# A change to a kernel

A Trainium2 kernel in Tile. Each change is traced through the code before it is run; then its result is given, and at the end why.

## The inputs

From the reference program:

~~~python
kernel_name = 'mk_prb_d2_jaxref_r4_85ad11'
~~~

The reference program's inputs, by name, type and shape:

~~~text
L0_attn_encodings: float32 [8, 1024, 256]
L0_attn_attn_W: float32 [256, 768]
L0_attn_attn_b: float32 [768]
L0_attn_out_W: float32 [256, 256]
L0_attn_out_b: float32 [256]
L0_ffn_router_w: float32 [256, 8]
L0_ffn_router_b: float32 [8]
L0_ffn_expert_w: float32 [8, 256, 256]
L0_ffn_expert_b: float32 [8, 256]
L1_attn_W1: float32 [512, 256]
L1_attn_b1: float32 [512]
L1_attn_W2: float32 [256, 512]
L1_attn_b2: float32 [256]
L1_attn_Wq: float32 [256, 256]
L1_attn_Wk: float32 [256, 256]
L1_attn_Wv: float32 [256, 256]
L1_attn_Wo: float32 [256, 256]
L1_ffn_W_exp: float32 [256, 1024]
L1_ffn_b_exp: float32 [1024]
L1_ffn_up_weights: float32 [10, 512, 2, 2]
L1_ffn_up_bias: float32 [1024]
L1_ffn_down_weights: float32 [10, 512, 2, 2]
L1_ffn_W_con: float32 [1024, 256]
L1_ffn_b_con: float32 [256]
L1_ffn_down_bias: float32 [256]
~~~

## The kernel

This version passes the check below. Parts that the changes do not touch are left out, as marked.

~~~python
import math
from collections import deque
from contextlib import ExitStack
import concourse.bass as bass
import concourse.tile as tile
from concourse import mybir
from concourse._compat import with_exitstack
F32 = mybir.dt.float32
U32 = mybir.dt.uint32
AF = mybir.ActivationFunctionType
ALU = mybir.AluOpType
AX = mybir.AxisListType
NB = 8
NTOK = 1024
D = 256
P = 128
NT = NTOK // P
NH = 16
NE = 8
DH = 1024
NST = 10
LN_EPS = 1e-5
EPS = 1e-6
MASKED = -10000.0
C_ID, C_NEG, C_TRI, C_CLAMP, C_CNT, C_DESC, C_ETA, C_KONE, C_MINE = (
    0, 128, 256, 384, 392, 400, 408, 410, 412,
)
C_UPTO, C_STEP, C_SLOT, C_ROW, C_END = 414, 478, 486, 502, 503
NS = NT + NE - 1
# ... lines 30 to 45 stand in the diff
    def piece(self, lane):
        task = lane[0]
        got = next(task.gen, None)
        self.holder = None
        if got is None:
# ... lines 51 to 58 stand in the diff
        return got
    def release(self):
        while self.holder is not None:
# ... lines 62 to 78 stand in the diff
            self.lent, self.spare = self.spare and self.holder is not None, False
            count += got > 0.0
            spent += got
        return budget - spent
    def rate(self):
        most, cost = 0.0, 0.0
        for task in sorted((t for x in self.lanes for t in x), key=lambda t: t.due):
            cost += max(task.cost, 0.0)
# ... lines 87 to 101 stand in the diff
                return
            self.release()
            moved = 0.0
# ... lines 105 to 111 stand in the diff
                        self.release()
        raise AssertionError(f"{late[0][0].gen} waits for what comes later")
class Ring:
    def __init__(self, n):
        self.n, self.users = n, []
    def has(self, count=1):
# ... lines 118 to 126 stand in the diff
def two_layers(ctx: ExitStack, tc: tile.TileContext, a: dict, out: bass.AP):
    nc = tc.nc
    PE, DVE, ACT, POOL, SP = nc.tensor, nc.vector, nc.scalar, nc.gpsimd, nc.sync
    const = ctx.enter_context(tc.tile_pool(name="const", bufs=1))
    work = ctx.enter_context(tc.tile_pool(name="work", bufs=2))
    small = ctx.enter_context(tc.tile_pool(name="small", bufs=2))
    ps_sc = ctx.enter_context(tc.tile_pool(name="ps_sc", bufs=3, space=bass.MemoryType.PSUM))
    ps_av = ctx.enter_context(tc.tile_pool(name="ps_av", bufs=1, space=bass.MemoryType.PSUM))
    ps_ms = ctx.enter_context(tc.tile_pool(name="ps_ms", bufs=1, space=bass.MemoryType.PSUM))
# ... lines 136 to 142 stand in the diff
        turn[0] += 1
        if alone[0] and turn[0] % 4 or fill.spare:
            return pair_bank(name)[:, 0, :]
        return ps_ms.tile([P, 512], F32, tag="ms", name=name)
    def load(name, shape, src):
        t = const.tile(shape, F32, tag=name, name=name)
# ... lines 149 to 152 left out
    def load_x(b):
        t = work.tile([P, NT, D], F32, tag="x", name=f"x_{b}", bufs=3)
# ... lines 155 to 159 left out
    tri = cst[:, C_TRI : C_TRI + P]
    clamp = cst[:, C_CLAMP : C_CLAMP + NT]
    count = cst[:, C_CNT : C_CNT + NT]
# ... lines 163 to 171 left out
    xs = {0: load_x(0)}
# ... lines 173 to 176 left out
    streamed = Ring(2)
    def stream(name):
        return work.tile([P, 2048], F32, tag="wst", name=name)
    xs[1], xs[2] = load_x(1), load_x(2)
# ... lines 181 to 195 left out
    mixed_d = tc.dram_tile([NS * P, D], F32, name="mixed_d")
    ones = const.tile([P, P], F32, tag="ones", name="ones")
    POOL.memset(ones, 1.0)
    half = const.tile([P, NT], F32, tag="half", name="half")
    POOL.memset(half, 0.5)
    nhalf = const.tile([P, NT], F32, tag="nhalf", name="nhalf")
    POOL.memset(nhalf, -0.5)
    masked = const.tile([P, 1], F32, tag="masked", name="masked")
    POOL.memset(masked, MASKED)
    all_vals = []
    for i in range(2):
        t = const.tile([P, NT, 8, 3, 16], F32, tag=f"vals{i}", name=f"vals{i}")
        POOL.memset(t[:, :, :, 1, :], 1.0)
        all_vals.append(t)
    negmax, negmax_h = [], []
    for par in range(2):
        t = const.tile([P, 4, P], F32, tag=f"negmax{par}", name=f"negmax{par}")
        POOL.memset(t, 0.0)
        negmax.append(t)
        negmax_h.append(t.rearrange("p t (h r) -> p t h r", r=32)[:, :, :, free_row[par]])
    zero = work.tile([P, NS * D // 2], F32, tag="h", name="zero")
    POOL.memset(zero, 0.0)
    slots = sorted_d[:, :].rearrange("(p j) d -> p (j d)", p=P)
    for i in range(2):
        SP.dma_start(slots[:, i * NS * D // 2 : (i + 1) * NS * D // 2], zero)
    downb = small.tile([P, D], F32, tag="bf", name="downb", bufs=3)
    SP.dma_start(downb, a["downb"].partition_broadcast(P))
    POOL.tensor_tensor(conb, conb, downb, ALU.add)
    FULL = 855.0
# ... lines 225 to 228 left out
    def stats(x, t, st, mv):
        DVE.bn_stats(st[:, t, :], x[:, t, :])
        DVE.bn_aggr(mv[:, t, :], st[:, t, :])
    def layernorm(x, xn, n, mv=None):
        if mv is None:
            st, mv = new_stats(n)
# ... lines 235 to 252 stand in the diff
                for i in range(4):
                    PE.transpose(
                        ps[:, i * P : (i + 1) * P], src[:, 4 * h + i, c * P : (c + 1) * P], ident
                    )
                copy = DVE.tensor_copy if c == 0 else ACT.copy
                copy(dst[:, c, h * 512 : (h + 1) * 512], ps)
                yield 4 * MOVE
    def project(ps, w, cols, rhs, h, both=(0, 1)):
        for c in both:
            PE.matmul(
# ... lines 263 to 265 left out
    def both(tag, n):
        return [
            work.tile([P, NTOK], F32, tag=f"{tag}{par}", name=f"{tag}{par}_{n}", bufs=1 + par)
            for par in range(2)
        ]
    class Attention:
# ... lines 272 to 275 left out
        def begin(self, g):
            n = self.n
            self.mm[g] = small.tile([P, NT, 4, 2], F32, tag="mm", name=f"mm_{n}_{g}", bufs=3)
            if self.causal:
                POOL.memset(self.mm[g][:, 0:4, :, 1], -3.0e38)
                self.e[g] = small.tile([P, NT, 4], F32, tag="e", name=f"e_{n}_{g}", bufs=3)
        def first(self, g):
            items = []
            for t in range(NT):
                top = (t + 1) * P if self.causal else NTOK
# ... lines 286 to 290 left out
        def max_step(self, g, t, k, w, pr):
            qT, kT, mm = self.q[g], self.k[g], self.mm[g]
            sc = pair_bank(f"mx_{self.n}_{g}_{t}_{k}_{pr}")
            for j in range(2):
                r = 32 * (2 * pr + j)
                PE.matmul(
# ... lines 297 to 305 left out
        def maxima(self, g, h):
# ... lines 307 to 317 left out
            DVE.tensor_scalar(neg, mx, -1.0, None, ALU.mult)
            ACT.activation(e, mx, AF.Exp, bias=masked, scale=-0.25)
            DVE.tensor_scalar(e, e, 1.0, None, ALU.min)
        def put_max(self, g, h):
            ps = pair_bank(f"nm_{self.n}_{g}_{h}")[:, 0, :]
            for i in range(4):
                PE.transpose(ps[:, i * P : (i + 1) * P], negmax[g % 2][:, i, :], ident)
            q = self.q[g][:, h * 512 : (h + 1) * 512]
            DVE.tensor_tensor(q, ps, q, ALU.add)
        def exp_step(self, g, h, kt, pr):
# ... lines 328 to 330 left out
            for j in range(2):
                r = 32 * (2 * pr + j)
                PE.matmul(
# ... lines 334 to 336 left out
            p = work.tile(
                [P, 2, 512], F32, tag="p", name=f"p_{self.n}_{g}_{h}_{kt}_{pr}", bufs=4
            )
            ACT.activation(p[:, :, c0:], sc[:, :, c0:], AF.Exp, scale=0.25)
            if self.causal and kt >= 4 * h:
                POOL.affine_select(
# ... lines 343 to 348 left out
        def last(self, h):
            return 4 * h + 3 if self.causal else NT - 1
        def weigh(self, g, h, av, kt, p2):
            c0, odd = self.skip(h, kt), g % 2
            for i in range(4):
                PE.matmul(
# ... lines 355 to 359 left out
                    start=(kt == 0), stop=(kt == self.last(h)),
                )
        def norm_out(self, g, h, av):
            u = work.tile([P, 512], F32, tag="u", name=f"u_{self.n}_{g}_{h}", bufs=1)
            ACT.copy(u, av)
            return u
        def norm(self, g, h, u):
            n, odd = self.n, g % 2
            if g == 0:
                self.on[h] = work.tile([P, 4, D], F32, tag="on", name=f"on_{n}_{h}")
            ps = pair_bank(f"ut_{n}_{g}_{h}")[:, 0, :]
            for i in range(4):
                PE.transpose(ps[:, i * P : (i + 1) * P], u[:, i * P : (i + 1) * P], ident)
# ... lines 373 to 379 left out
            if self.causal:
                eh = self.e[g][:, 4 * h : 4 * h + 4, :]
                es = work.tile([P, 4, 4, 16], F32, tag="es", name=f"es_{n}_{g}_{h}", bufs=1)
                POOL.tensor_tensor(
                    es, mine_of(self.later[:, 4 * h : 4 * h + 4, :]),
                    eh.unsqueeze(3).to_broadcast([P, 4, 4, 16]), ALU.mult,
                )
                ec = small.tile([P, 4, 4], F32, tag="ec", name=f"ec_{n}_{g}_{h}")
                POOL.tensor_tensor(
                    ec, eh, count[:, 4 * h : 4 * h + 4].unsqueeze(2).to_broadcast([P, 4, 4]),
                    ALU.mult,
# ... lines 391 to 396 left out
            DVE.tensor_tensor(
                mine_of(self.on[h]), num, rc.unsqueeze(3).to_broadcast([P, 4, 4, 16]), ALU.mult
            )
        def outputs(self, h):
            self.oT = work.tile([P, 2, 512], F32, tag="oT", name=f"oT_{self.n}_{h}", bufs=1)
            for c in range(2):
                ps = bank(f"ot_{self.n}_{h}_{c}")
                for i in range(4):
                    PE.transpose(
                        ps[:, i * P : (i + 1) * P], self.on[h][:, i, c * P : (c + 1) * P], ident
                    )
                copy = DVE.tensor_copy if c == 0 else ACT.copy
                copy(self.oT[:, c, :], ps)
                yield 4 * MOVE
    def add_to_all(x, bias):
# ... lines 412 to 418 stand in the diff
        if bias is None:
            DVE.tensor_copy(dst, src)
        else:
# ... lines 422 to 433 stand in the diff
        yield from layernorm(x, xn, n)
        yield from in_xT0.take()
        xT = work.tile([P, 2, NTOK], F32, tag="xT0", name=f"xT_{n}", bufs=1)
        yield from transposed(xn, xT, n)
        xT0[b] = xT
        xn0[b] = xn, slot
# ... lines 440 to 448 stand in the diff
                PE.matmul(
                    ps[:, : D + NE], xT[:, c, t * P : (t + 1) * P], wvr0[:, c, :],
                    start=(c == 0), stop=(c == 1),
                )
            put_values(att.vals, t, ps, bvr0)
            DVE.tensor_tensor(logits[:, t, :], ps[:, D : D + NE], bvr0[:, D:], ALU.add)
            yield FULL
        shape = [P, NT, NE]
        top = small.tile([P, NT], F32, tag="top", name=f"top_{n}")
        hot = small.tile(shape, F32, tag="hot", name=f"hot_{n}")
        gate = small.tile([P, NT], F32, tag="gate", name=f"gate_{n}")
        DVE.tensor_reduce(top, logits, AX.X, ALU.max)
        top_b = top.unsqueeze(2).to_broadcast(shape)
# ... lines 462 to 479 stand in the diff
        rank = small.tile(shape, F32, tag="rank", name=f"rank_{n}", bufs=1)
        tot = small.tile(shape, F32, tag="tot", name=f"tot_{n}", bufs=1)
        of_e = small.tile([P, 3, NE], F32, tag="of_e", name=f"of_e_{n}", bufs=1)
        num, end, base = of_e[:, 0], of_e[:, 1], of_e[:, 2]
        ps = bank(f"rank_{n}")
        PE.matmul(ps[:, : NT * NE], tri, hot, start=True, stop=True)
        PE.matmul(ps[:, P : P + NT * NE], ones, hot, start=True, stop=True)
        psv = ps[:, : 2 * P].rearrange("p (i f) -> p i f", i=2)[:, :, : NT * NE]
        DVE.tensor_copy(rank, psv[:, 0].rearrange("p (t e) -> p t e", e=NE))
        DVE.tensor_copy(tot, psv[:, 1].rearrange("p (t e) -> p t e", e=NE))
        yield 2 * MOVE
# ... lines 491 to 497 stand in the diff
            sq, tot[:, 0].unsqueeze(2).to_broadcast(square),
            tiles_from.unsqueeze(1).to_broadcast(square), ALU.is_gt,
        )
        DVE.tensor_reduce(num, sq, AX.X, ALU.add)
# ... lines 502 to 508 stand in the diff
        DVE.tensor_tensor(rank, rank, hot, ALU.mult)
        top = small.tile([P, NT], F32, tag="top", name=f"pos_{n}")
# ... lines 511 to 517 stand in the diff
            wide, end.unsqueeze(1).to_broadcast(shape), slot_no.unsqueeze(2).to_broadcast(shape),
            ALU.is_le,
        )
        ex = small.tile([P, NS], F32, tag="ex", name=f"ex_{n}", bufs=1)
        DVE.tensor_reduce(ex, wide, AX.X, ALU.add)
# ... lines 523 to 529 stand in the diff
            POOL.indirect_dma_start(
                sorted_d[:, :], bass.IndirectOffsetOnAxis(ap=slot_of[:, t : t + 1], axis=0),
# ... lines 532 to 538 stand in the diff
    def later0(att):
        n = att.n
        slot = None
        if att.b:
            slot = yield from second.take()
            later = work.tile([P, NT, D], F32, tag="second", name=f"later_{n}", bufs=1)
# ... lines 545 to 565 stand in the diff
        n, xT = att.n, xT0[att.b]
        q, k = both("qT", f"{n}_{c}"), both("kT", f"{n}_{c}")
        for par in range(2):
            att.q[2 * c + par], att.k[2 * c + par] = q[par], k[par]
        for h in range(2):
            cols = slice(h * 512, (h + 1) * 512)
            ps = bank(f"q_{n}_{c}_{h}")
            project(ps, wqk0, c * P, xT, h)
            for par in range(2):
                DVE.tensor_scalar(
                    q[par][:, cols], ps, mine[:, par : par + 1], bqk0[:, 0, c, par : par + 1],
                    ALU.mult, ALU.add,
                )
            yield 2 * FULL
            ps = bank(f"k_{n}_{c}_{h}")
# ... lines 581 to 583 left out
                    k[par][:, cols], ps, AF.Identity, bias=bqk0[:, 1, c, par : par + 1],
                    scale=mine[:, par : par + 1],
                )
            yield 2 * FULL
        if c == 1:
# ... lines 589 to 596 stand in the diff
            if s < NS:
                SP.dma_start(halves[:, s % 2, 3 * D :], sorted_d[s * P : (s + 1) * P, :])
                POOL.indirect_dma_start(
# ... lines 600 to 609 stand in the diff
            ps = bank(f"e_{b}_{s}")
            if s:
                w, tok = halves[:, (s - 1) % 2, : 3 * D], halves[:, (s - 1) % 2, 3 * D :]
                for c in range(2):
                    PE.matmul(
# ... lines 615 to 617 left out
            if s < NS:
                was = work.tile([P, D], F32, tag="gT", name=f"et_{b}_{s}")
                for c in range(2):
                    o = D + c * P
                    PE.transpose(
# ... lines 623 to 625 left out
            if s:
                DVE.tensor_tensor(tok, ps[:, :D], w[:, 2 * D :], ALU.add)
                SP.dma_start(mixed_d[(s - 1) * P : s * P, :], tok)
                fetch(s + 1)
            if s == NS - 1:
# ... lines 631 to 662 stand in the diff
                t = 4 * h + i
                ps = bank(f"y_{n}_{t}")
                for c in range(2):
                    PE.matmul(
                        ps[:, :D], att.oT[:, c, i * P : (i + 1) * P], outw[:, c, :],
                        start=(c == 0), stop=(c == 1),
                    )
                DVE.tensor_tensor(x[:, t, :], ps[:, :D], x[:, t, :], ALU.add)
                stats(x, t, *sums)
                yield FULL
        mean_of[b] = sums[1]
        if att.slot is not None:
            second.free(att.slot)
    def butterfly(w, bias, own, other, stages, n, on):
        def scaled(c, s):
            t = small.tile([P, D], F32, tag="bf", name=f"bf_{n}_{s}_{c}", bufs=3)
            if on is ACT:
                ACT.activation(t, w[:, c, :], AF.Copy, scale=own[:, s, c : c + 1])
            else:
                POOL.tensor_scalar(t, w[:, c, :], own[:, s, c : c + 1], None, ALU.mult)
            return t
        for s in stages:
            partner = None
            if bias is not None:
                partner = small.tile([P, 8], F32, tag="bfb", name=f"bfb_{n}_{s}")
            if s < 7:
                st = 1 << s
                swap = small.tile([P, P], F32, tag=f"swap_{n}", name=f"swap_{n}_{s}", bufs=1)
                to = swap.rearrange("p (b e r) -> p b e r", e=2, r=st)
                of = ident.rearrange("p (b e r) -> p b e r", e=2, r=st)
                for i in range(2):
                    POOL.tensor_copy(to[:, :, i, :], of[:, :, 1 - i, :])
                yield Later(1)
                for c in range(0, 8, 2):
                    ps = bank(f"bf_{n}_{s}_{c}")
                    PE.matmul(ps, swap, w[:, c : c + 2, :], start=True, stop=True)
                    for i in range(2):
                        t = scaled(c + i, s)
                        DVE.scalar_tensor_tensor(
                            w[:, c + i, :], ps[:, i * D : (i + 1) * D],
                            other[:, s, c + i : c + i + 1], t, ALU.mult, ALU.add,
                        )
                    yield FULL
                if bias is not None:
                    ps = bank(f"bfb_{n}_{s}")
                    PE.matmul(ps[:, :8], swap, bias, start=True, stop=True)
                    DVE.tensor_copy(partner, ps[:, :8])
            else:
                st = 1 << (s - 7)
                for c in range(8):
# ... lines 713 to 716 left out
                    DVE.scalar_tensor_tensor(
                        tc_, w[:, d, :], other[:, s, c : c + 1], tc_, ALU.mult, ALU.add
                    )
                    DVE.scalar_tensor_tensor(
                        w[:, d, :], w[:, c, :], other[:, s, d : d + 1], td, ALU.mult, ALU.add
                    )
                    POOL.tensor_copy(w[:, c, :], tc_)
                    yield Later(1)
                if bias is not None:
# ... lines 726 to 729 left out
            if bias is not None:
                DVE.tensor_tensor(partner, partner, other[:, s, :], ALU.mult)
                DVE.tensor_tensor(bias, bias, own[:, s, :], ALU.mult)
                DVE.tensor_tensor(bias, bias, partner, ALU.add)
    def fold_up():
        wx = work.tile([P, 8, D], F32, tag="xT1", name="wx", bufs=1)
        SP.dma_start(wx, chunks(a["wexpt"]))
        yield Later(4)
        yield from butterfly(wx, bexp, coef[:, 0], coef[:, 1], range(NST), "up", POOL)
        DVE.tensor_tensor(bexp, bexp, upb, ALU.add)
        wexp = work.tile([P, 4, 512], F32, tag="gm", name="wexp", bufs=1)
        for dc in range(2):
            for h in range(2):
                ps = bank(f"wx_{dc}_{h}")
                for i in range(4):
                    PE.transpose(
                        ps[:, i * P : (i + 1) * P], wx[:, 4 * h + i, dc * P : (dc + 1) * P], ident
                    )
                ACT.copy(wexp[:, 2 * dc + h], ps)
                yield 4 * MOVE
        SP.dma_start(wexp_d, wexp.rearrange("p c f -> p (c f)"))
        folded.append(0)
    def fold_down():
        wcon = work.tile([P, 8, D], F32, tag="vT", name="wcon", bufs=1)
        SP.dma_start(wcon, chunks(a["wcon"]))
        yield Later(4)
        stages = range(NST - 1, -1, -1)
        yield from butterfly(wcon, None, coef[:, 2], coef[:, 3], stages, "dn", ACT)
        SP.dma_start(wcon_d, wcon.rearrange("p c f -> p (c f)"))
        folded.append(1)
    xT1, vT1, gm1, mean_of = {}, {}, {}, {}
    folded = []
    def root(name, src, n):
        t = small.tile([P, NT], F32, tag=name, name=f"{name}_{n}")
        POOL.tensor_tensor(t, src, half, ALU.pow)
        return t
    def clipped(y, n):
        ss = small.tile([P, NT], F32, tag="ss", name=f"ss_{n}")
        for t in range(NT):
            DVE.tensor_scalar(y[:, t, :], y[:, t, :], 8.0, -8.0, ALU.min, ALU.max)
# ... lines 770 to 786 stand in the diff
        yield from layernorm(x, xn, n, mean_of[b])
        yield from in_xT1.take(1, 2)
        xT = work.tile([P, 2, NTOK], F32, tag="xT1", name=f"xT_{n}", bufs=1)
        yield from transposed(xn, xT, n)
        xT1[b] = xT
        yield from add_to_all(x, conb)
        ss, y0 = yield from clipped(xn, n)
# ... lines 794 to 799 left out
        DVE.tensor_scalar(zz, z, -1.0, None, ALU.add)
        DVE.tensor_scalar(t0, z, 1.0, None, ALU.add)
        DVE.tensor_tensor(zz, zz, t0, ALU.mult)
        zr = root("zr", zz, n)
        DVE.tensor_tensor(t0, d0, d0, ALU.mult)
# ... lines 805 to 823 stand in the diff
        vT1[b] = vT
# ... lines 825 to 830 stand in the diff
                PE.matmul(
                    ps[:, :D], vT[:, c, t * P : (t + 1) * P], wv1[:, c, :],
                    start=(c == 0), stop=(c == 1),
                )
            put_values(att.vals, t, ps)
            yield FULL
# ... lines 837 to 845 stand in the diff
        w2t = w12[:, 1024:].rearrange("p (c f) -> p c f", c=4)
# ... lines 847 to 856 stand in the diff
                ps = bank(f"h1_{n}_{h}_{k}")
                project(ps, w1t, k * P, xT, h, (0,))
                yield Part(FULL)
# ... lines 860 to 865 stand in the diff
                    PE.matmul(
                        ps, w2t[:, m, c * P : (c + 1) * P], hT[:, m, :],
                        start=(m == 0), stop=(m == 3),
                    )
                    if m < 3:
                        yield Part(FULL)
                g = gm[:, c, h * 512 : (h + 1) * 512]
                ACT.activation(g, ps, AF.Tanh, bias=b2[:, c : c + 1])
                DVE.tensor_scalar(g, g, 0.1, eta[:, c : c + 1], ALU.mult, ALU.add)
                yield FULL
        gm1[b] = gm
        streamed.free(slot)
        in_xT1.free(b)
    def project1(att, c):
        n, b = att.n, att.b
        vT, gm = vT1[b], gm1[b]
# ... lines 882 to 884 left out
        for h in range(2):
            cols = slice(h * 512, (h + 1) * 512)
            ps = bank(f"q_{n}_{c}_{h}")
            project(ps, wqk1, c * P, vT, h)
            for par in range(2):
                DVE.scalar_tensor_tensor(
                    q[par][:, cols], ps, mine[:, par : par + 1], gm[:, c, cols],
                    ALU.mult, ALU.mult,
                )
            yield 2 * FULL
            ps = bank(f"k_{n}_{c}_{h}")
# ... lines 896 to 899 left out
                    scale=mine[:, par : par + 1],
                )
            yield 2 * FULL
        if c == 1:
            in_vT.free(b)
# ... lines 905 to 916 stand in the diff
        for h in range(2):
            hT = [
                work.tile([P, 4, 512], F32, tag="h", name=f"f_{b}_{h}_{i}") for i in range(2)
            ]
            was, alone[0] = alone[0], True
            for k in range(8):
                ps = bank(f"f_{b}_{h}_{k}")
                project(ps, wexp, k * P, xT, h)
                ACT.activation(hT[k // 4][:, k % 4, :], ps, AF.Gelu, bias=bexp[:, k : k + 1])
            alone[0] = was
            yield 1.0
            for i in range(4):
                t = 4 * h + i
                ps = bank(f"w_{b}_{t}")
                for k in range(8):
                    PE.matmul(
                        ps[:, :D], hT[k // 4][:, k % 4, i * P : (i + 1) * P], wcon[:, k, :],
                        start=(k == 0), stop=(k == 7),
                    )
                    if k % 2 and k < 7:
                        yield Part(FULL)
# ... lines 938 to 949 stand in the diff
                ps = bank(f"o_{n}_{h}_{i}")
                for c in range(2):
                    PE.matmul(
                        ps[:, :D], att.oT[:, c, i * P : (i + 1) * P], wo1[:, c, :],
                        start=(c == 0), stop=(c == 1),
                    )
                ACT.activation(o[:, 4 * h + i, :], ps[:, :D], AF.Copy, scale=0.1)
                yield FULL
        att.o = o
    def add1(att):
        x, o = xs[att.b], att.o
        _, o0 = yield from clipped(o, att.n)
# ... lines 962 to 965 left out
        first.free(att.slot)
# ... lines 967 to 969 left out
    atts = [
        Attention(f"{'ab'[layer]}{b}", b, layer == 0, all_vals[i % 2])
        for i, (layer, b) in enumerate(order)
    ]
    at = {key: att for key, att in zip(order, atts)}
    groups = [(att, g) for att in atts for g in range(4)]
    starts = [0]
    for att, g in groups:
        starts.append(starts[-1] + sum(att.last(h) + 1 for h in range(2)))
    def store_and_load(b):
        if b >= 0:
            SP.dma_start(out[b].rearrange("(t p) d -> p t d", p=P), xs.pop(b))
        if b + 3 < NB:
            xs[b + 3] = load_x(b + 3)
        yield Later(1)
    def begin_attention(i):
        layer, b = order[i]
        s = starts[4 * i : 4 * i + 5]
        if i == len(atts) - 2:
# ... lines 989 to 999 stand in the diff
            fill.add(1, route0(at[0, 0]), 1, s[1])
            fill.add(1, prepare0(at[0, 1]), 4 * FULL, s[3])
# ... lines 1002 to 1019 stand in the diff
            if b + 1 < NB:
                fill.add(0, prepare1(at[1, b + 1]), 8 * FULL, s[3], 0, 24)
                fill.add(3, metric1(at[1, b + 1]), 32 * FULL, s[4] + 8 if b + 2 < NB else s[3])
            if b + 2 < NB:
                fill.add(1, gates0(at[0, b + 2]), 8 * FULL, s[1] + 4, s[0] + 2, 12)
# ... lines 1025 to 1034 stand in the diff
        def __init__(self, i, h):
            self.i, self.h = i, h
            self.att, self.g = groups[i]
            self.due = 2 * (starts[i] + h * (self.att.last(0) + 1)) - 3
            mine = [x for x in self.att.first(self.g) if x[0] // 4 == h]
            self.items = {pr: deque(x for x in mine if x[3] == pr) for pr in range(2)}
# ... lines 1041 to 1045 left out
    open_to, now = 0, 0
# ... lines 1047 to 1049 left out
    def first_pass(pr):
# ... lines 1051 to 1055 left out
        if not half.left():
            half.att.maxima(half.g, half.h)
            to_put.append((now, halves.popleft()))
    def weigh(att, g, h, kt, pair):
# ... lines 1060 to 1062 left out
        if kt == att.last(h):
            return att, g, h, att.norm_out(g, h, att.av)
        return None
    def quota():
        most, left = 0.0, 0
        for half in halves:
            if half.i >= open_to:
                break
            left += half.left()
            most = max(most, left / max(1, half.due - now))
        return min(2, math.ceil(most))
    def put(until):
        while to_put and to_put[0][0] < until:
            half = to_put.popleft()[1]
            half.att.put_max(half.g, half.h)
    for task in (prepare0(at[0, 0]), gates0(at[0, 0]), later0(at[0, 0]), rows_of(0)):
        for _ in task:
            pass
    open_to = 2
    begin_attention(0)
    while halves[0].i == 0:
# ... lines 1084 to 1086 left out
        put(now)
        now += 1
    put(now + 1)
    alone[0] = False
    now = 0
    held = turned = urgent = None
    for i, (att, g) in enumerate(groups):
        if i and g == 0:
            begin_attention(i // 4)
        if i % 2 and i + 1 < len(groups):
            urgent = rows_of(i + 1)
        for h in range(2):
            while halves and (halves[0].i, halves[0].h) <= (i, h):
                first_pass(1)
# ... lines 1101 to 1106 stand in the diff
                pair = []
                for pr in range(2):
                    pair.append(att.exp_step(g, h, kt, pr))
                    for j in range(quota()):
                        first_pass(1 - pr if j == 0 else pr)
                    if pr == 0 and held is not None:
                        turned = weigh(*held)
                    elif turned is not None:
                        turned[0].norm(*turned[1:])
                        turned = None
                    put(now - 1)
                    if urgent is not None:
                        fill.release()
                        cost = next(urgent, None)
                        if cost is None:
                            urgent, open_to = None, i + 3
                            fill.debt = max(fill.debt, -FULL)
                        else:
                            fill.debt -= cost
                    if urgent is None:
                        fill.advance(pr == 1, 1 - att.skip(h, kt) / 512)
                    now += 1
# ... lines 1129 to 1131 left out
    fill.step += 1000000
    fill.finish_due()
    alone[0] = True
    for task in (finish1(att), add1(att), store_and_load(att.b)):
        for _ in task:
            pass
def _constants(np):
# ... lines 1139 to 1143 left out
    masked = NTOK - 1 - (np.arange(NT)[None, :] * P + p[:, None])
# ... lines 1145 to 1149 left out
    c[:, C_UPTO : C_UPTO + NE * NE] = np.tri(NE).reshape(-1)
# ... lines 1151 to 1158 left out
def _layout(np, i):
    f = lambda name: np.asarray(i[name])
    def pairs(w):
        own, fwd, bwd = (np.zeros((NST, DH), np.float32) for _ in range(3))
        for s in range(NST):
            v = w[s].reshape(-1, 1 << s, 2, 2)
            to = lambda p, q: np.stack([p, q], axis=1).reshape(DH)
            own[s] = to(v[:, :, 0, 0], v[:, :, 1, 1])
            fwd[s] = to(v[:, :, 0, 1], v[:, :, 1, 0])
            bwd[s] = to(v[:, :, 1, 0], v[:, :, 0, 1])
        return own, fwd, bwd
# ... lines 1170 to 1180 left out
    up, upf, _ = pairs(f("L1_ffn_up_weights"))
    dn, _, dnb = pairs(f("L1_ffn_down_weights"))
    arrays = {
        "x": f("L0_attn_encodings"),
        "consts": _constants(np),
        "wqk0": np.concatenate([q0, k0], axis=1),
        "bqk0": bqk,
        "wvr0": np.concatenate([v0, f("L0_ffn_router_w")], axis=1),
        "bvr0": np.concatenate([bv0, f("L0_ffn_router_b")]),
        "ew": np.concatenate(
            [
                f("L0_ffn_expert_w").reshape(NE, 2, P, D).transpose(0, 2, 1, 3).reshape(NE * P, 2 * D),
                np.repeat(f("L0_ffn_expert_b"), P, axis=0),
            ],
            axis=1,
# ... lines 1196 to 1205 left out
        "wqk1": np.concatenate([f("L1_attn_Wq").T, f("L1_attn_Wk").T], axis=1),
# ... lines 1207 to 1212 left out
        "wcon": f("L1_ffn_W_con"),
    }
    return {k: np.ascontiguousarray(v) for k, v in arrays.items()}
def kernel(**inputs):
    import numpy as np
    import concourse.bacc as bacc
    from concourse.bass_utils import run_bass_kernel_spmd
# ... lines 1220 to 1228 left out
    out = nc.dram_tensor("out", (NB, NTOK, D), F32, kind="ExternalOutput").ap()
# ... lines 1230 to 1233 left out
~~~

## The check

Each version is built for the chip and then run in the instruction-level simulator with its race detector on. The run must end, and the outputs must be finite and agree with the reference within bounds. A version can fail by a data race, a semaphore race, a deadlock, NaN or inf, wrong values, a read of memory that it has not written, or a refusal by the build. The simulator fills memory that was never written with NaN and refuses most reads of bytes that still belong to an earlier tile. Tile gives a tile its slot at its first write; tiles of one tag take their slots in the order in which the code first writes them, while other ready work may be reordered; a deadlock over slots is found when the kernel is built. The race detector takes semaphore waits and drains, with what follows from them, as order. Queue order serves between TensorE's matmuls and transposes, except in the row-tile case below; on another engine it does not order a compute instruction's write after an earlier compute instruction's read, whatever the distance. It also counts as data races, when nothing orders them, two engines on one PSUM bank and 32-partition quadrant, reads included; two matmuls from different row tiles of one tiling mode into one bank and quadrant; and two Pool instructions in which different Q7 cores both read or both write the same 16 partitions, the cores being counted from each operand's start partition. A wait on an engine's compute instruction covers its earlier compute instructions. Most reads of SBUF or PSUM bytes last written under another tensor's name are refused, padding included.

## Change 1, to the kernel above

~~~diff
--- before.py
+++ after.py
@@ -30,16 +30,20 @@
 class Later:
     def __init__(self, steps):
         self.steps = steps
+class Rest(Later):
+    pass
 class Part:
     def __init__(self, cost):
         self.cost = cost
 class Task:
     def __init__(self, gen, cost, due, after=0, lead=0):
         self.gen, self.cost, self.due, self.ready = gen, cost, due, after
+        self.light = True
         self.rank = due - lead
 class Fill:
     def __init__(self, lanes, share):
         self.lanes, self.step, self.debt = [deque() for _ in range(lanes)], 0, 0.0
+        self.now = 0.0
         self.share, self.holder, self.spare, self.lent = share, None, False, False
     def add(self, lane, *task):
         self.lanes[lane].append(Task(*task))
@@ -51,8 +55,10 @@
             lane.popleft()
             return 0.0
         if isinstance(got, Later):
-            task.ready = self.step + got.steps
+            task.ready = self.now + got.steps
+            task.light = isinstance(got, Rest)
             return 0.0
+        task.light = False
         if isinstance(got, Part):
             self.holder, got = lane, got.cost
         task.cost -= got
@@ -62,17 +68,19 @@
             self.debt -= self.piece(self.holder)
         self.lent = False
     def spend(self, budget, least):
-        spent, count = 0.0, 0
+        spent, count, got = 0.0, 0, 0.0
         while spent < max(budget, least):
             if self.holder is not None:
+                if count and budget - spent < 400.0:
+                    break
                 spent += self.piece(self.holder)
                 self.lent = self.lent and self.holder is not None
                 count = 1
                 continue
-            ready = [x for x in self.lanes if x and x[0].ready <= self.step]
+            ready = [x for x in self.lanes if x and x[0].ready <= self.now]
             if not ready:
                 return min(budget - spent, 0.0)
-            if count and budget - spent < 400.0:
+            if count and budget - spent < 400.0 or count > 1 and got < 600.0:
                 break
             self.spare = count % 2 == 1
             got = self.piece(min(ready, key=lambda x: x[0].rank))
@@ -87,15 +95,23 @@
             most = max(most, cost / max(1, task.due - self.step))
         return most
     def advance(self, last, size):
+        self.now = self.step + 0.5 * last
+        if self.holder is None:
+            self.idle_engines()
         if last:
-            self.debt += max(self.share * size, self.rate())
+            self.debt = max(self.debt + self.share * size, self.rate())
             self.debt = self.spend(self.debt, 500.0 * (self.debt > -2500.0))
             return
         if self.lent:
             self.release()
         if self.debt > 800.0 and self.holder is not None:
             self.debt = self.spend(self.debt, 0.0)
+    def idle_engines(self):
+        for lane in self.lanes:
+            if lane and lane[0].light and lane[0].ready <= self.now:
+                self.piece(lane)
     def finish_due(self):
+        stuck = 0
         for _ in range(100000):
             late = [x for x in self.lanes if any(t.due <= self.step for t in x)]
             if not late:
@@ -105,7 +121,8 @@
             for x in late:
                 moved += self.piece(x)
                 self.release()
-            if not moved:
+            stuck = 0 if moved else stuck + 1
+            if stuck > 20:
                 for x in self.lanes:
                     if x and x not in late:
                         self.piece(x)
@@ -118,9 +135,15 @@
         return not any(self.users[: max(0, len(self.users) + count - self.n)])
     def take(self, count=1, users=1):
         while not self.has(count):
-            yield Later(1)
+            yield Rest(0.5)
         self.users += [users] * count
         return len(self.users) - count
+    def claim(self):
+        self.users.append(1)
+        return len(self.users) - 1
+    def wait(self, i):
+        while any(self.users[: max(0, i + 1 - self.n)]):
+            yield Rest(0.5)
     def free(self, i):
         self.users[i] -= 1
 @with_exitstack
@@ -136,7 +159,7 @@
     ctx.enter_context(tc.manual_schedule())
     alone = [True]
     turn = [0]
-    fill = Fill(5, 1000.0)
+    fill = Fill(6, 700.0)
     def pair_bank(name):
         return ps_sc.tile([P, 2, 512], F32, tag="sc", name=name)
     def bank(name):
@@ -235,18 +258,19 @@
             for t in range(NT):
                 stats(x, t, st, mv)
                 if t % 2:
-                    yield Later(1)
+                    yield Rest(0.5)
         rs = small.tile([P, NT], F32, tag="rs", name=f"rs_{n}")
         DVE.tensor_scalar_add(rs, mv[:, :, 1], LN_EPS)
         POOL.tensor_tensor(rs, rs, nhalf, ALU.pow)
-        yield Later(1)
+        yield Rest(0.5)
         for t in range(NT):
             DVE.tensor_scalar(
                 xn[:, t, :], x[:, t, :], mv[:, t, 0:1], rs[:, t : t + 1], ALU.subtract, ALU.mult
             )
             if t % 2:
-                yield Later(1 + t // 7)
+                yield Rest(0.5) if t < NT - 1 else Later(2)
     def transposed(src, dst, n):
+        yield Later(0)
         for h in range(2):
             for c in range(2):
                 ps = bank(f"tp_{n}_{h}_{c}")
@@ -412,7 +436,7 @@
         for t in range(NT):
             POOL.tensor_tensor(x[:, t, :], x[:, t, :], bias, ALU.add)
             if t % 2:
-                yield Later(1)
+                yield Rest(0.5)
     def put_values(vals, t, ps, bias=None):
         dst = vals[:, t, :, 0:3:2, :]
         src = ps[:, :D].rearrange("p (q e d) -> p q e d", e=2, d=16)
@@ -422,12 +446,12 @@
             bv = bias[:, :D].rearrange("p (q e d) -> p q e d", e=2, d=16)
             DVE.tensor_tensor(dst, src, bv, ALU.add)
     xT0, xn0, gates_of, route_of = {}, {}, {}, {}
-    first, second, mixed = Ring(1), Ring(1), set()
+    first, second, sent, mixed = Ring(1), Ring(1), set(), set()
     in_xT0, in_xT1, in_vT, in_gm, in_sorted = Ring(1), Ring(1), Ring(1), Ring(1), Ring(1)
     def prepare0(att):
         b, n = att.b, att.n
         while b not in xs:
-            yield Later(1)
+            yield Rest(0.5)
         x = xs[b]
         slot = yield from first.take()
         xn = work.tile([P, NT, D], F32, tag="first", name=f"xn_{n}", bufs=1)
@@ -440,9 +464,10 @@
     def gates0(att):
         b, n = att.b, att.n
         while b not in xT0:
-            yield Later(1)
+            yield Rest(0.5)
         xT = xT0[b]
         logits = small.tile([P, NT, NE], F32, tag="lg", name=f"lg_{n}", bufs=1)
+        yield Later(0)
         for t in range(NT):
             ps = bank(f"v_{n}_{t}")
             for c in range(2):
@@ -462,18 +487,18 @@
         DVE.tensor_tensor(hot, logits, top_b, ALU.is_equal)
         DVE.tensor_tensor(logits, logits, top_b, ALU.subtract)
         ACT.activation(logits, logits, AF.Exp)
-        yield Later(1)
+        yield Rest(0.5)
         DVE.tensor_reduce(gate, logits, AX.X, ALU.add)
         DVE.reciprocal(gate, gate)
         DVE.tensor_tensor(hot, hot, desc.unsqueeze(1).to_broadcast(shape), ALU.mult)
         DVE.tensor_reduce(top, hot, AX.X, ALU.max)
-        yield Later(1)
+        yield Rest(0.5)
         DVE.tensor_tensor(hot, hot, top.unsqueeze(2).to_broadcast(shape), ALU.is_equal)
         gates_of[b] = hot, gate
     def route0(att):
         b, n = att.b, att.n
         while b not in gates_of:
-            yield Later(1)
+            yield Rest(0.5)
         yield Later(1)
         hot, gate = gates_of[b]
         shape = [P, NT, NE]
@@ -491,7 +516,7 @@
         for t in range(NT - 2, -1, -1):
             POOL.tensor_tensor(rank[:, t], rank[:, t], tot[:, t + 1], ALU.add)
             POOL.tensor_tensor(tot[:, t], tot[:, t], tot[:, t + 1], ALU.add)
-        yield Later(1)
+        yield Rest(0.5)
         square = [P, NE, NE]
         sq = work.tile(square, F32, tag="es", name=f"sq_{n}", bufs=1)
         DVE.tensor_tensor(
@@ -502,7 +527,7 @@
         DVE.tensor_tensor(sq, upto, num.unsqueeze(1).to_broadcast(square), ALU.mult)
         DVE.tensor_reduce(end, sq, AX.X, ALU.add)
         DVE.tensor_tensor(base, end, num, ALU.subtract)
-        yield Later(1)
+        yield Rest(0.5)
         DVE.scalar_tensor_tensor(
             rank, base.unsqueeze(1).to_broadcast(shape), float(P), rank, ALU.mult, ALU.add
         )
@@ -511,7 +536,7 @@
         DVE.tensor_reduce(top, rank, AX.X, ALU.add)
         slot_of = small.tile([P, NT], U32, tag="slot", name=f"slot_{n}")
         DVE.tensor_copy(slot_of, top)
-        yield Later(1)
+        yield Rest(0.5)
         shape = [P, NS, NE]
         wide = work.tile(shape, F32, tag="es", name=f"wide_{n}", bufs=1)
         DVE.tensor_tensor(
@@ -523,7 +548,7 @@
         DVE.tensor_scalar(ex, ex, float(NE - 1), float(P), ALU.min, ALU.mult)
         rows = small.tile([P, NS], U32, tag="rows", name=f"rows_{n}")
         DVE.tensor_scalar(rows, ex, row, None, ALU.add)
-        yield Later(1)
+        yield Rest(0.5)
         xn, held = xn0.pop(b)
         yield from in_sorted.take()
         for t in range(NT):
@@ -532,7 +557,7 @@
                 xn[:, t, :], None,
             )
             if t % 2:
-                yield Later(1)
+                yield Rest(0.5)
         first.free(held)
         route_of[b] = slot_of, rows, gate
         yield from add_to_all(xs[b], outb)
@@ -545,21 +570,22 @@
         else:
             later = work.tile([P, NT, D], F32, tag="h", name=f"later_{n}")
         att.slot = slot
-        rest = None
+        yield Later(0)
+        rest = new = None
         for t in range(NT - 1, -1, -1):
-            ps = bank(f"later_{n}_{t}")
             own = att.vals[:, t, :, 0:3:2, :]
-            PE.matmul(ps[:, :D], tri, own, start=True, stop=(rest is None))
-            if rest is not None:
-                PE.matmul(ps[:, :D], ones, rest, start=False, stop=True)
-            ACT.copy(later[:, t, :], ps[:, :D])
             if t:
                 new = small.tile([P, 8, 2, 16], F32, tag="rest", name=f"rest_{n}_{t}")
                 if rest is None:
                     POOL.tensor_copy(new, own)
                 else:
                     POOL.tensor_tensor(new, rest, own, ALU.add)
-                rest = new
+            ps = bank(f"later_{n}_{t}")
+            PE.matmul(ps[:, :D], tri, own, start=True, stop=(rest is None))
+            if rest is not None:
+                PE.matmul(ps[:, :D], ones, rest, start=False, stop=True)
+            ACT.copy(later[:, t, :], ps[:, :D])
+            rest = new
             yield FULL
         att.later = later
     def project0(att, c):
@@ -589,8 +615,8 @@
             in_xT0.free(att.b)
     def experts(b):
         while b not in route_of:
-            yield Later(1)
-        slot_of, rows, gate = route_of[b]
+            yield Rest(0.5)
+        rows = route_of[b][1]
         slot = yield from streamed.take()
         halves = stream(f"ew_{b}").rearrange("p (i f) -> p i f", i=2)
         def fetch(s):
@@ -600,10 +626,9 @@
                     halves[:, s % 2, : 3 * D], None, a["ew"],
                     bass.IndirectOffsetOnAxis(ap=rows[:, s : s + 1], axis=0),
                 )
-        yield Later(1)
         fetch(0)
         fetch(1)
-        yield Later(1)
+        yield Later(2)
         was = None
         for s in range(NS + 1):
             yield Later(2)
@@ -631,32 +656,33 @@
                 in_sorted.free(b)
             yield FULL * (s > 0) + 2 * MOVE * (s < NS)
         streamed.free(slot)
-        slot = yield from streamed.take()
-        back = stream(f"back_{b}").rearrange("p (t d) -> p t d", d=D)
-        yield Later(2)
-        for t in range(NT):
-            POOL.indirect_dma_start(
-                back[:, t], None, mixed_d[:, :],
-                bass.IndirectOffsetOnAxis(ap=slot_of[:, t : t + 1], axis=0),
-            )
-            if t % 2:
-                yield Later(1)
-        yield Later(1)
-        x = xs[b]
-        for t in range(NT):
-            DVE.scalar_tensor_tensor(
-                x[:, t, :], back[:, t], gate[:, t : t + 1], x[:, t, :], ALU.mult, ALU.add
-            )
-            if t % 2:
-                yield Later(1)
-        streamed.free(slot)
+        sent.add(b)
+    def collect(b):
+        while b not in sent:
+            yield Rest(0.5)
+        slot_of, _, gate = route_of[b]
+        x, back = xs[b], {}
+        for t in range(NT + 1):
+            if t < NT:
+                back[t] = work.tile([P, D], F32, tag="gT", name=f"back_{b}_{t}")
+                POOL.indirect_dma_start(
+                    back[t], None, mixed_d[:, :],
+                    bass.IndirectOffsetOnAxis(ap=slot_of[:, t : t + 1], axis=0),
+                )
+            if t:
+                DVE.scalar_tensor_tensor(
+                    x[:, t - 1, :], back.pop(t - 1), gate[:, t - 1 : t], x[:, t - 1, :],
+                    ALU.mult, ALU.add,
+                )
+            yield Rest(2)
         mixed.add(b)
     def finish0(att):
         b, n = att.b, att.n
         x = xs[b]
         while b not in mixed:
-            yield Later(1)
+            yield Rest(0.5)
         sums = new_stats(f"b{b}")
+        yield Later(0)
         for h in range(2):
             yield from att.outputs(h)
             for i in range(4):
@@ -770,17 +796,17 @@
             junk = small.tile([P, D], F32, tag="bf", name=f"junk_{n}_{t}", bufs=3)[:, 1:]
             ACT.activation(junk, y[:, t, 1:], AF.Square, accum_out=ss[:, t : t + 1])
             if t % 2:
-                yield Later(1)
+                yield Rest(0.5)
         y0 = small.tile([P, NT], F32, tag="y0", name=f"y0_{n}")
         DVE.tensor_scalar(y0, ss, 1.0, EPS, ALU.add, ALU.add)
         y0 = root("y0r", y0, n)
-        yield Later(1)
+        yield Rest(0.5)
         return ss, y0
     def prepare1(att):
         b, n = att.b, att.n
         x = xs[b]
         while len(folded) < 2 or b not in mean_of:
-            yield Later(1)
+            yield Rest(0.5)
         ring, tag = (second, "second") if b else (first, "first")
         slot = yield from ring.take()
         xn = work.tile([P, NT, D], F32, tag=tag, name=f"xn_{n}", bufs=1)
@@ -805,19 +831,19 @@
         DVE.tensor_tensor(t0, ss, t0, ALU.subtract)
         DVE.tensor_scalar(t0, t0, EPS, None, ALU.max)
         dn = root("dn", t0, n)
-        yield Later(1)
+        yield Rest(0.5)
         DVE.tensor_tensor(z, z, zr, ALU.add)
         ACT.activation(z, z, AF.Ln)
         DVE.tensor_scalar(dn, dn, EPS, None, ALU.add)
         DVE.reciprocal(dn, dn)
-        yield Later(1)
+        yield Rest(0.5)
         DVE.tensor_scalar(z, z, 1e-3, None, ALU.max)
         DVE.tensor_tensor(z, z, dn, ALU.mult)
         DVE.tensor_copy(xn[:, :, 0], d0)
         for t in range(NT):
             DVE.tensor_scalar(xn[:, t, :], xn[:, t, :], z[:, t : t + 1], None, ALU.mult)
             if t % 2:
-                yield Later(1)
+                yield Rest(0.5)
         yield from in_vT.take(1, 2)
         vT = work.tile([P, 2, NTOK], F32, tag="vT", name=f"vT_{n}", bufs=1)
         yield from transposed(xn, vT, f"v{n}")
@@ -825,6 +851,7 @@
         ring.free(slot)
     def values1(att):
         n, vT = att.n, vT1[att.b]
+        yield Later(0)
         for t in range(NT):
             ps = bank(f"v_{n}_{t}")
             for c in range(2):
@@ -837,9 +864,6 @@
         in_vT.free(att.b)
     def metric1(att):
         b, n = att.b, att.n
-        while b not in xT1:
-            yield Later(1)
-        yield from in_gm.take()
         slot = yield from streamed.take()
         w12 = stream(f"w12_{b}")
         w1t = w12[:, :1024].rearrange("p (c f) -> p c f", c=2)
@@ -847,10 +871,12 @@
         SP.dma_start(w1t, chunks(a["w1t"]))
         SP.dma_start(w2t, chunks(a["w2t"]))
         yield Later(3)
+        while b not in xT1:
+            yield Later(1)
         xT = xT1[b]
         if b == 0:
             DVE.tensor_tensor(b1, b1, w1c, ALU.subtract)
-        gm = work.tile([P, 2, NTOK], F32, tag="gm", name=f"gm_{n}", bufs=1)
+        gm = None
         for h in range(2):
             hT = work.tile([P, 4, 512], F32, tag="h", name=f"hT_{n}_{h}")
             for k in range(4):
@@ -860,6 +886,10 @@
                 project(ps, w1t, k * P, xT, h, (1,))
                 ACT.activation(hT[:, k, :], ps, AF.Tanh, bias=b1[:, k : k + 1])
                 yield FULL
+            if gm is None:
+                yield from in_gm.take()
+                gm = work.tile([P, 2, NTOK], F32, tag="gm", name=f"gm_{n}", bufs=1)
+                yield Later(0)
             for c in range(2):
                 ps = bank(f"g_{n}_{c}_{h}")
                 for m in range(4):
@@ -905,12 +935,15 @@
             in_gm.free(b)
     def butterflies(b):
         while b not in xT1:
-            yield Later(1)
-        slot = yield from streamed.take(2)
-        wexp, wcon = stream(f"wexp_{b}"), stream(f"wcon_{b}")
+            yield Rest(0.5)
+        slot = yield from streamed.take()
+        slot_c = streamed.claim()
+        wexp = stream(f"wexp_{b}")
         SP.dma_start(wexp, wexp_d)
+        wexp = wexp.rearrange("p (c f) -> p c f", c=2)
+        yield from streamed.wait(slot_c)
+        wcon = stream(f"wcon_{b}")
         SP.dma_start(wcon, wcon_d)
-        wexp = wexp.rearrange("p (c f) -> p c f", c=2)
         wcon = wcon.rearrange("p (c f) -> p c f", c=8)
         yield Later(3)
         x, xT = xs[b], xT1[b]
@@ -938,12 +971,13 @@
                 DVE.tensor_tensor(x[:, t, :], ps[:, :D], x[:, t, :], ALU.add)
                 yield FULL
         streamed.free(slot)
-        streamed.free(slot + 1)
+        streamed.free(slot_c)
         in_xT1.free(b)
     def finish1(att):
         b, n = att.b, att.n
         att.slot = yield from first.take()
         o = work.tile([P, NT, D], F32, tag="first", name=f"o_{n}", bufs=1)
+        yield Later(0)
         for h in range(2):
             yield from att.outputs(h)
             for i in range(4):
@@ -989,11 +1023,11 @@
             fill.share /= 2
         if i:
             prev = atts[i - 1]
-            soon = s[0] + (7 if layer else 4)
+            soon = s[0] + (12 if layer else 8)
             if prev.causal:
-                fill.add(0, finish0(prev), 12 * FULL, soon, s[0] + 1)
+                fill.add(0, finish0(prev), 12 * FULL, soon, s[0] + 1, 8)
             else:
-                fill.add(0, finish1(prev), 11 * FULL, soon, s[0] + 1)
+                fill.add(0, finish1(prev), 11 * FULL, soon, s[0] + 1, 8)
                 fill.add(0, add1(prev), 0, s[2])
                 fill.add(0, store_and_load(prev.b), 0, s[2])
         if layer == 0 and b == 0:
@@ -1002,18 +1036,20 @@
             fill.add(1, gates0(at[0, 1]), 8 * FULL, s[4])
             fill.add(1, route0(at[0, 1]), 1, s[4])
             fill.add(1, later0(at[0, 1]), 8 * FULL, s[4])
-            fill.add(2, experts(0), 20 * FULL, s[4])
-            fill.add(2, experts(1), 20 * FULL, starts[9])
+            fill.add(2, experts(0), 20 * FULL, s[4] - 16, 0, 16)
+            fill.add(2, collect(0), 0, s[4])
+            fill.add(2, experts(1), 20 * FULL, starts[8] - 16, 0, 16)
+            fill.add(2, collect(1), 0, starts[8])
             fill.add(4, fold_up(), 30 * FULL, s[4] + 4)
             fill.add(3, fold_down(), 28 * FULL, s[4] + 4)
         elif layer == 0 and b == 1:
             fill.add(0, prepare1(at[1, 0]), 8 * FULL, s[3])
             fill.add(0, values1(at[1, 0]), 8 * FULL, s[4])
             fill.add(3, metric1(at[1, 0]), 32 * FULL, s[3])
-            fill.add(2, butterflies(0), 32 * FULL, starts[10])
+            fill.add(5, butterflies(0), 32 * FULL, starts[10])
         elif layer == 0:
             fill.add(3, values1(at[1, b - 1]), 8 * FULL, s[4])
-            fill.add(2, butterflies(b - 1), 32 * FULL, s[4] + 20)
+            fill.add(5, butterflies(b - 1), 32 * FULL, s[4] + 20)
         else:
             if b == 0:
                 fill.add(1, prepare0(at[0, 2]), 4 * FULL, s[2], s[0] + 2)
@@ -1025,10 +1061,11 @@
                 fill.add(1, route0(at[0, b + 2]), 1, s[2], 0, 20)
                 fill.add(1, later0(at[0, b + 2]), 8 * FULL, s[4])
                 fill.add(2, experts(b + 2), 20 * FULL, s[4] + 16, 0, 48)
+                fill.add(4, collect(b + 2), 0, s[4] + 42)
             if b == NB - 2:
                 fill.add(0, values1(at[1, b + 1]), 8 * FULL, s[4])
             if b == NB - 1:
-                fill.add(2, butterflies(b), 32 * FULL, s[4])
+                fill.add(5, butterflies(b), 32 * FULL, s[4])
         if layer == 0 and 1 < b < NB - 1:
             fill.add(1, prepare0(at[0, b + 1]), 4 * FULL, s[4] + 4, s[2] + 2, 20)
     class Half:
@@ -1101,6 +1138,7 @@
             put(now + 1)
             for kt in range(att.last(h) + 1):
                 fill.step += 1
+                fill.now = fill.step
                 alone[0] = True
                 fill.finish_due()
                 alone[0] = False
~~~

### Trace

1. The hunks in order.
   - `Rest`, `light`, `now`: a host-side scheduler that decides emission order.
   - `spend`, `advance`, `idle_engines`, `finish_due`: host-side too; `spend` also sets `spare`, by which `bank` picks `ps_sc` or `ps_ms`.
   - `Ring.claim` and `Ring.wait`: bookkeeping for tag `wst`.
   - `Fill(6, 700.0)`: one more lane.
   - `Later` becomes `Rest` in layernorm, gates0, route0, clipped and prepare1; `Later(0)` precedes PE work.
   - `later0`: the `rest` sum moves above the matmuls (tag `rest`).
   - `experts` loses its tail; `collect` gathers through tag `gT` (two buffers) instead of `wst`.
   - `metric1`: takes `wst` before it waits for `xT1`, and takes `gm` after the first half of hT.
   - `butterflies`: takes one slot and claims the second.
   - Deadlines: `soon` becomes 8 or 12; butterflies go to lane 5, collect to lanes 2 and 4.

2. `later0`: does `rest` (two slots) lose a live tile?
   - t=7: `new`=own7; the matmul uses tri alone; rest=own7.
   - t=6: `new`=own7+own6 in the second slot; the matmul with ones reads own7.
   - t=5: `new` needs own7's slot. Its readers, the Pool add and the matmul of t=6, are already emitted.
   - t=0: no new tile; the matmul reads rest_1, the sum of tiles 1 to 7.
   - Each sum excludes its own tile, as before, and `rest = new` comes after the reads.

3. `collect`, slots of `gT`.
   - t=0 gathers back_0. t=1 gathers back_1, and DVE reads back_0. t=2 needs back_0's slot, whose only reader was emitted at t=1.
   - t=8 issues no gather and reads back_7. All eight tiles are consumed once, with gate columns 0 to 7.
   - The gather names all 128 partitions and D columns, so every byte DVE reads was written under that name.
   - The whole tile as operand is ordinary here: `top.unsqueeze(2)` uses one as an access pattern.

4. Can `was` of another batch's `experts` share `gT` with `collect`? `was` lives across a yield, and so does back_t. With both live, back_{t+1} would wait for a reader emitted later.
   - Batches 0 and 1: experts(0), collect(0), experts(1), collect(1) are one FIFO in lane 2, and experts(2) enters the same lane later.
   - Later batches: collect(b+2) in lane 4 is due at `s[4] + 42`. A causal attention is 4·(4+8)=48 steps, and experts(b+3) is added only when the following layer-1 attention begins.
   - `finish_due` drives late tasks to completion, so collect ends at least 6 steps earlier.
   - The same count keeps `mixed_d` from being overwritten before its gather and keeps the two `slot` and `gate` buffers valid. This closes on the deadlines.

5. `wst` ring: does first-write order still match the ring?
   - Suppose butterflies holds index i and claims i+1. Another `take` has length i+2 and tests `users[: i+1]`, which includes wexp at i. It stays blocked until butterflies frees it.
   - `wait(i+1)` tests `users[: i]`, so wcon starts once everything before wexp is free.
   - Each taker writes directly after its take: metric1 loads w1t, experts calls `fetch(0)`.
   - The order of writes is the order of indices.

6. Does early taking in metric1 make a cycle? metric1(b+1) holds a slot and waits for `xT1[b+1]`. That waits for `in_xT1`, freed by butterflies(b), which needs both slots. The cycle exists only if metric1(b+1) takes before butterflies(b) claims.
   - butterflies(b) is added at layer-0 attention b+1, with lane 5 to itself, and is polled as a light task. Its `xT1[b]` was due earlier.
   - experts(b+1), due 16 steps into that attention, and metric1(b), due 8 steps in, precede it. At 48 steps the claim is long made.
   - metric1(b+1) is added only after those 48 steps.
   - For b=0, experts(1) is due at `starts[8] - 16` and metric1(0) at `starts[7]`, while metric1(1) enters at starts[8]; 12 steps remain for the claim.
   - The cycle does not arise.

7. metric1 holds an `h` tile while it waits for `in_gm`. Could butterflies want both `h` slots then?
   - butterflies(b) must have finished before `xT1[b+1]` exists.
   - butterflies(b+1) cannot pass `streamed.wait` until metric1(b+1) frees its slot.
   - `in_gm` is freed in project1(b) at c==1, early in attention b and independent of both. Closed.

8. `on` has two slots, and `soon` grew to 8 in layer 0. The new attention's `norm` for g=0, h=0 comes after 4 steps, in step 5, and needs the slot of prev.on[0]. Is `outputs(0)` of finish1(prev) emitted by then?
   - Lead 8 makes its rank s[0]. It is ready at s[0]+1, and `idle_engines` starts it there.
   - `rate()` gives at least 11·855/7 = 1343 units in step 1, and `self.debt = max(...)` applies that as a floor.
   - Of the competitors, experts has a lower rank (s[0]-32) but yields `Later(2)` between pieces. metric1 ranks at s[0]+8.
   - `outputs(0)` is two pieces, so steps 1 to 3 emit them.
   - `first` is free by then, since route0 released it in the preceding attention.
   - For layer 1, norm falls in step 9, with rank s[0] again. The margin is real but rests on priority rather than on the deadline.

9. Can `idle_engines` lose a holder by running several lanes? A `Part` would have to come from a task whose `light` is true.
   - metric1 yields `Later(3)`, then `Later(0)` after `in_gm`. butterflies yields `Later(3)`.
   - Both clear `light` before any `Part`.
   - A bank accumulation is therefore not left open under another task.

10. `second`: could later0(b+2) take it before prepare1(b+1), which would then wait for finish0(b+2)?
    - finish0 frees it by step 12, and prepare1 is next in lane 0, polled first.
    - later0 stands behind gates0 and the many rests of route0 in lane 1. Closed.

11. `x`: finish0 waits for `mixed`, which collect adds after its last accumulation. store_and_load in the next attention comes after butterflies' due step. `finish_due` allows 20 idle rounds before it moves other lanes, and collect uses ten. SBUF shows no new tag.

12. Weighing. No step gives a certain fault. The riskiest access is the write of the new `on[0]` in step 5, a possible slot deadlock at build, closed by `fill.add(0, finish1(prev), 11 * FULL, soon, s[0] + 1, 8)` with the floor in `advance`. Next is `gT` sharing, closed by collect's due step. The forecast is a pass, with a slot deadlock the main alternative.

Verdict before the run: it passes the check (chance of passing: 75 in 100).

### Result

The version passed the check. It also gave the right result on a Trainium2 chip.

## Why change 1 passed

A near version deadlocked:

~~~text
DeadlockException: Deadlock detected!
Tile back_1_6_5613 (needed by I-5616, InstDMACopy from kernel.py::668) is waiting for a slot of tag 'gT' of pool 'work' (bufs=2); all of that tag's slots are held by back_1_4_5456, back_1_5_5561.
Tile on_b0_0_5492 (needed by I-5500, InstTensorTensor from kernel.py::421) is waiting for a slot of tag 'on' of pool 'work' (bufs=2); all of that tag's slots are held by on_a1_0_3430, on_a1_1_3718.
Tile tp_a2_0_0_5567 (needed by I-5568, InstMatmult from kernel.py::278) is waiting for a slot of tag 'ms' of pool 'ps_ms' (bufs=1); all of that tag's slots are held by w_0_3_5461.
[cut]
~~~

From that version to this one:

~~~diff
--- before.py
+++ after.py
@@ -1039,6 +1039,6 @@
             fill.add(2, experts(0), 20 * FULL, s[4] - 16, 0, 16)
             fill.add(2, collect(0), 0, s[4])
-            fill.add(2, experts(1), 20 * FULL, starts[9] - 16)
-            fill.add(2, collect(1), 0, starts[9])
+            fill.add(2, experts(1), 20 * FULL, starts[8] - 16, 0, 16)
+            fill.add(2, collect(1), 0, starts[8])
             fill.add(4, fold_up(), 30 * FULL, s[4] + 4)
             fill.add(3, fold_down(), 28 * FULL, s[4] + 4)
~~~

The weakest place is batch 1, at the start of attention `b0`. `on` has two slots, and the near run shows both held by `on_a1_0` and `on_a1_1`. Their readers are the transposes in `outputs`, run by `finish0(at[0, 1])`, which first loops on `while b not in mixed`. Only the end of `collect(1)` adds to `mixed`.

`b0` is not causal, so a half has 8 steps and a group 16, giving starts[9] = starts[8] + 16. The first `norm` falls about step 9. The near version let `collect(1)` run until `starts[9]`, with `experts(1)` due at starts[8]. The write of `on_b0_0` (I-5500) was therefore emitted amid the gathers: `back_1_4_5456` precedes it, `back_1_5_5561` follows.

Likely the DVE read of `back_1_4`, emitted after the gather of `back_1_5`, queues behind I-5500, so `back_1_6` gets no `gT` slot; I-5500 itself waits for `outputs`, not yet emitted.

Here `fill.add(2, collect(1), 0, starts[8])`, with `experts(1)` due 16 steps earlier, makes `finish_due` complete the collection no later than the last step before `b0`. `finish0` can then emit `outputs(0)` before the `norm`. The safe rule that code and message suggest: emit a slot's last reader before the next writer of that slot.

The trace in hindsight. The forecast was right. Step 8 decided it: it named the deadlock over `on`. But it worked through `finish1` before a causal attention and left out `finish0`'s wait for `mixed`. Step 11 noted that wait only for `x`, and step 12 quoted the `finish1` line, whereas the near run failed at `on_b0_0`, kept safe by `collect(1)`'s due step.

False: step 8, "with rank s[0] again". For layer 1 `soon` is s[0] + 12 and the lead 8, so the rank is s[0] + 4.

Step 8's norm timing rests partly on left-out lines that set `held`; step 7's "early in attention b" rests on left-out `rows_of`. The pass settles the build-time slot doubts of steps 4, 6, 7, 8 and 10 for this version.

To carry over. When a change moves work into a separately scheduled task, follow each flag it sets to the tasks that wait on it, and check that its due step precedes the next writer of every slot those waiting tasks must release, at the first batches too.
